# A change to a kernel

A Trainium2 kernel in raw Bass. Each change is traced through the code before it is run; then its result is given, and at the end why.

## The inputs

The reference program's inputs, by name, type and shape:

~~~text
x: float32 [1250, 1024]
src: int32 [20000]
dst: int32 [20000]
edge_weight: float32 [20000]
L0_gnn_wenc: float32 [500, 1024]
L0_gnn_benc: float32 [500]
L0_gnn_wdec: float32 [1024, 500]
L0_gnn_bdec: float32 [1024]
L0_gnn_conv_weight: float32 [500, 500]
L0_gnn_lin_weight: float32 [500, 500]
L0_ffn_rhs: float32 [1024, 1024]
L1_gnn_W1: float32 [1024, 512]
L1_gnn_b1: float32 [512]
L1_gnn_Wg: float32 [4, 1024, 1]
L1_gnn_bg: float32 [4, 1]
L1_ffn_W_r: float32 [1024, 1024]
L1_ffn_W_k: float32 [1024, 1024]
L1_ffn_W_v: float32 [1024, 1024]
L1_ffn_mu_r: float32 [1024]
L1_ffn_mu_k: float32 [1024]
~~~

## The kernel

This version passes the check below. Parts that the changes do not touch are left out, as marked.

~~~python
from contextlib import ExitStack
import concourse.bass as bass
from concourse import mybir
F32 = mybir.dt.float32
BF16 = mybir.dt.bfloat16
F32R = mybir.dt.float32r
I32 = mybir.dt.int32
I16 = mybir.dt.int16
ALU = mybir.AluOpType
ACT = mybir.ActivationFunctionType
AX = mybir.AxisListType
N, D, E = 1250, 1024, 20000
TN = 125
NT = N // TN
CH = E // TN
EMB = 500
MB = EMB // TN
KD = D // 128
H = 512
STEPS = 4
W = 22
NWIN = -(-N // W)
PADN = 1275
HALF = 512
MAGIC = float(3 << 22)
EPS = 1e-5
COLS = [(0, 418), (418, 416), (834, 416)]
RING = 5
PARTS = 3 * NT
SLOTS = 4
DENSE = 3 * MB * KD + NT * MB
X_PARTS = [(0, 1), (1, 2), (3, 7)]
GROUPS = [(0, 4), (4, 4), (8, 2)]
HALVES = 2
HT = NT // HALVES
HN = HT * TN
BLOCKS = 3 * KD
HP = HN + 1
HGROUPS = [(0, 314), (314, 312)]
REAL = [(0, 314), (314, 311)]
OPERAND = [0, 1, 1, 0]
MIX_AT = {5: (0, 1, 2), 6: (3, 4, 5), 7: (6, 7)}
STORES = [(0, 4), (4, 6), (6, 8)]
ARENA = 52360
SPLIT = 35744
def group_end(n):
    return KD * min(n + 1, 12) + MB * max(n + 1 - 12, 0)
def build(nc, x, src, dst, edge_w, wenc_t, benc, wdec_t, bdec, conv, lin_t, rhs, W1, b1, Wg, bg,
          W_ffn, mu_r, mu_k, out):
    with ExitStack() as ctx:
        def sem(name):
            return ctx.enter_context(nc.semaphore(name))
        def sb(name, shape, dt=F32):
            return ctx.enter_context(nc.sbuf_tensor(name, shape, dt))
        arena_low = sb("arena_low", [128, SPLIT])
        arena_high = sb("arena_high", [128, ARENA - SPLIT])
        arena_base = nc.sbuf_base - 4 * ARENA
        def own(name, off, shape, dt=F32R):
            return nc.alloc_sbuf_tensor_at(name, shape, dt, offset=arena_base + 4 * off)
        def aligned(off):
            return -(-off // 8) * 8
        def at(off, n, rows=TN):
            if off + n <= SPLIT:
                return arena_low[0:rows, off:off + n]
            return arena_high[0:rows, off - SPLIT:off - SPLIT + n]
        def tiles(off, a, b, rows=TN):
            return at(off, a * b, rows).rearrange("p (a b) -> p a b", b=b)
        edges = tiles(0, 2 * NT, PADN)
        counts = edges[:, NT:2 * NT, :]
        X = tiles(0, NT, D)
        o_tail = NT * D
        assert PADN >= N + W
        raw2 = [at(o_tail + b * D, D, 128) for b in range(2)]
        xT = tiles(o_tail, KD, TN, 128)
        o_a = aligned(2 * NT * PADN)
        xlnT = tiles(o_a, KD, N, 128)
        h2 = tiles(o_a, NT, EMB)
        qT = at(o_a, NT * KD * TN // 2, 128).bitcast(BF16).rearrange("p (t k n) -> p t k n", t=NT, k=KD)
        counts16 = at(NT * PADN, NT * N // 2).bitcast(I16).rearrange("p (s n) -> p s n", n=N)
        g_lo = own("g_lo", NT * PADN + NT * N // 2, [128, NT, H])
        g_hi = own("g_hi", o_a, [128, NT, H])
        o_b = aligned(o_a + NT * H)
        houtT = tiles(o_b, MB, N)
        state = own("state", o_b, [128, NT, H], F32)[0:TN]
        o_c = aligned(o_b + NT * H)
        assert o_c == SPLIT
        wenc = tiles(o_c, KD, EMB, 128)
        wdec = tiles(o_c, MB, D)
        w1 = tiles(o_c, KD, H, 128)
        m_scratch = own("m_scratch", o_c, [128, RING, 4 * TN], F32)
        o_hi = aligned(o_c + RING * 4 * TN)
        o_lo = aligned(o_hi + RING * 4 * TN)
        m_hi = own("m_hi", o_hi, [128, RING, 4 * TN])
        m_lo = own("m_lo", o_lo, [128, RING, 4 * TN])
        diag = tiles(o_lo + RING * 4 * TN, NT, TN)
        o_d = o_c + KD * H
        hT = tiles(o_d, MB, N)
        qR = at(o_d, KD * D // 2, 128).bitcast(BF16).rearrange("p (k n) -> p k n", k=KD)
        o_e = aligned(o_d + NT * H)
        xin = [at(o_e + b * D, D) for b in range(2)]
        y = [at(o_e + (2 + b) * D, D) for b in range(2)]
        convw = tiles(o_e, MB, EMB)
        linw = tiles(o_e + 2 * D, MB, EMB)
        raw1 = [at(o_e + b * D, D, 128) for b in range(2)]
        qtile = [at(o_e + b * D // 2, D // 2).bitcast(BF16) for b in range(2)]
        b1_row = at(o_e, H)
        tmp = [at(o_e + D + b * H, H) for b in range(2)]
        o_f = aligned(o_e + 4 * D)
        bdec_row = at(o_f, D)
        rs_row = at(o_f + D, D, 128)
# ... lines 111 to 114 left out
        def columns(i, k=1):
            return at(o_f + i * CH, k * CH)
# ... lines 117 to 126 left out
        win_hot = at(o_e + 2 * D + SLOTS * 252, SLOTS * NT * W // 2).bitcast(BF16).rearrange("p (b w) -> p b w", b=SLOTS)
        w_raw = [own(f"w_raw{b}", o_tail + b * D, [128, D], F32) for b in range(2)]
        o_xop = [aligned(o_tail + 2 * D), o_a]
        x_hi = [own(f"x_hi{b}", o_xop[b], [128, KD, HP]) for b in range(2)]
        x_lo = [own(f"x_lo{b}", aligned(o_xop[b] + KD * HP), [128, KD, HP]) for b in range(2)]
        o_mixed = aligned(o_xop[0] + 2 * KD * HP)
# ... lines 133 to 141 left out
        prod = [at(o_f + D + b * HN, HN, 128) for b in range(2)]
        assert o_mixed + 2 * HP <= o_w[0] and o_w[0] + D <= o_a
        assert o_xop[1] + 2 * KD * HP <= SPLIT and o_mixt + 2 * HN <= o_e + 2 * D
        assert aligned(o_e + 2 * D) + 2 * D <= o_f and o_w[1] + D <= ARENA
        ident = sb("ident", [128, 128])
        identb = sb("identb", [128, 128], BF16)
# ... lines 148 to 162 left out
        linv = sb("linv", [128, NT])
        magic = sb("magic", [128, 2])
        dot_a = sb("dot_a", [128, NT])
        dot_b = sb("dot_b", [128, NT])
        bias_b = sb("bias_b", [128, STEPS * NT])
        bg_row = sb("bg_row", [128, STEPS])
        mu = sb("mu", [128, 4, KD])
        ps = ctx.enter_context(nc.psum_tensor("ps", [128, 8, HALF], F32))
        def bank(i, n=HALF, rows=TN, o=0):
            return ps[0:rows, i, o:o + n]
        def tile_of(a, t):
            return a[:, bass.ds(t, 1), :].rearrange("p a d -> p (a d)")
        ld_edges, ld_enc, ld_conv, ld_lin, ld_dec = (sem("ld_edges"), sem("ld_enc"), sem("ld_conv"),
                                                       sem("ld_lin"), sem("ld_dec"))
        ld_x = [sem("ld_x0"), sem("ld_x1")]
        ld_X = [sem(f"ld_X{i}") for i in range(len(X_PARTS))]
        ld_raw1 = [sem("ld_raw1_0"), sem("ld_raw1_1")]
        ld_raw2 = [sem("ld_raw2_0"), sem("ld_raw2_1")]
        ld_w1, ld_b1, ld_small, ld_bdec = sem("ld_w1"), sem("ld_b1"), sem("ld_small"), sem("ld_bdec")
        ld_wg = [sem("ld_wg0"), sem("ld_wg1")]
        ld_block = [sem("ld_block0"), sem("ld_block1")]
        consts = sem("consts")
        matrices_zero, plain_ready, part01_ready, part2_ready, deg_rows = (
            sem("matrices_zero"), sem("plain_ready"), sem("part01_ready"), sem("part2_ready"), sem("deg_rows"))
        ln_var, ln_std, ln_step, ln_out = sem("ln_var"), sem("ln_std"), sem("ln_step"), sem("ln_out")
        turned, turned_out = sem("turned"), sem("turned_out")
        prep, prep_max, npass_set, window_set = sem("prep"), sem("prep_max"), sem("npass_set"), sem("window_set")
        hot_ready, chunk_sum, chunk_added, edges_done = (sem("hot_ready"), sem("chunk_sum"), sem("chunk_added"),
                                                         sem("edges_done"))
        deg_sum, deg_col, deg_root, dis_set = sem("deg_sum"), sem("deg_col"), sem("deg_root"), sem("dis_set")
        counts_set = sem("counts_set")
        mm, mm_out = sem("mm"), sem("mm_out")
        dec_mm, dec_out, xb_ready = sem("dec_mm"), sem("dec_out"), sem("xb_ready")
        rabs, rmax, rmax_all, rscale, rmul, rround, rq = (sem("rabs"), sem("rmax"), sem("rmax_all"), sem("rscale"), sem("rmul"),
                                                    sem("rround"), sem("rq"))
        q_step, q_rounded, q_turned, q_copied = sem("q_step"), sem("q_rounded"), sem("q_turned"), sem("q_copied")
        int_mm, int_scaled, x2_ready = sem("int_mm"), sem("int_scaled"), sem("x2_ready")
        g0_mm, g0_out, g0_added, dots = sem("g0_mm"), sem("g0_out"), sem("g0_added"), sem("dots")
        bias_set, diag_set, a_row, tanh_out = sem("bias_set"), sem("diag_set"), sem("a_row"), sem("tanh_out")
        m_set, hi_set, lo_set, g_hi_set, g_lo_set = (sem("m_set"), sem("hi_set"), sem("lo_set"), sem("g_hi_set"),
                                                     sem("g_lo_set"))
        slot_free, g_mm, g_out, x3_ready = sem("slot_free"), sem("g_mm"), sem("g_out"), sem("x3_ready")
        mu_set, part_mix, mix_set, x_hi_set, x_lo_set = (sem("mu_set"), sem("part_mix"), sem("mix_set"),
                                                         sem("x_hi_set"), sem("x_lo_set"))
        half_turned, half_copied, col_set = sem("half_turned"), sem("half_copied"), sem("col_set")
        zero_col = sem("zero_col")
        w_hi_set, w_lo_set, block_mm = sem("w_hi_set"), sem("w_lo_set"), sem("block_mm")
        relu_set = sem("relu_set")
        gate_set, act_set, act_hi_set, act_lo_set = (sem("gate_set"), sem("act_set"), sem("act_hi_set"),
                                                     sem("act_lo_set"))
        prod_set, turned_back, y_out = sem("prod_set"), sem("turned_back"), sem("y_out")
        stored = sem("stored")
        x_t = x.rearrange("(t p) d -> p t d", p=TN)
        out_t = out.rearrange("(t p) d -> p t d", p=TN)
        rhs_t = rhs.rearrange("(k p) n -> p k n", p=128)
        NG = 12 + NT + 12
        NM = STEPS * PARTS
        part_list = [(g, t0, cnt, s) for g, (t0, cnt) in enumerate(GROUPS) for s in range(NT)]
        block = ctx.enter_context(nc.Block())
        @block.sync
        def _(sp):
# ... lines 224 to 231 left out
            sp.dma_start(benc_c[0:TN, :], benc).then_inc(ld_enc, 16)
            sp.dma_start(bg_row[0:TN, :], bg.partition_broadcast(TN)).then_inc(ld_small, 16)
            sp.dma_start(mu[:, 0, :], mu_r).then_inc(ld_small, 16)
            sp.dma_start(mu[:, 1, :], mu_k).then_inc(ld_small, 16)
            sp.wait_ge(ln_out, NT)
            sp.dma_start(convw, conv.rearrange("(k p) m -> p k m", p=TN)).then_inc(ld_conv, 16)
            sp.wait_ge(edges_done, 1)
            sp.dma_start(linw, lin_t.rearrange("(k p) m -> p k m", p=TN)).then_inc(ld_lin, 16)
            sp.dma_start(bdec_row, bdec.partition_broadcast(TN)).then_inc(ld_bdec, 16)
            sp.wait_ge(mm, 12)
            sp.dma_start(wdec, wdec_t.rearrange("(k p) m -> p k m", p=TN)).then_inc(ld_dec, 16)
            sp.wait_ge(mm, 12 + NT)
            for k in range(KD):
                if k >= 2:
                    sp.wait_ge(rmax, k - 1)
                sp.dma_start(raw1[k % 2], rhs_t[:, k, :]).then_inc(ld_raw1[k % 2], 16)
            sp.wait_ge(mm, NG)
            for i, (t0, k) in enumerate(X_PARTS):
                sp.dma_start(X[:, t0:t0 + k, :], x_t[:, t0:t0 + k, :]).then_inc(ld_X[i], 16)
            for k in range(KD):
                if k >= 2:
                    sp.wait_ge(rq, k - 1)
                sp.dma_start(raw2[k % 2], rhs_t[:, k, :]).then_inc(ld_raw2[k % 2], 16)
            sp.wait_ge(dec_mm, 2 * NT)
            sp.dma_start(w1, W1.rearrange("(k p) m -> p k m", p=128)).then_inc(ld_w1, 16)
            sp.wait_ge(q_turned, NT)
            sp.dma_start(b1_row, b1.partition_broadcast(TN)).then_inc(ld_b1, 16)
            sp.wait_ge(xb_ready, NT)
            sp.dma_start(wg_row[0], Wg[0].partition_broadcast(TN)).then_inc(ld_wg[0], 16)
            sp.wait_ge(int_scaled, 2 * NT)
            sp.dma_start(wg_row[1], Wg[1].partition_broadcast(TN)).then_inc(ld_wg[1], 16)
            sp.wait_ge(g0_out, NT)
            for b in range(2):
                sp.dma_start(w_raw[b][:], W_ffn[b]).then_inc(ld_block[b], 16)
            for k in range(2, STEPS):
                sp.wait_ge(dots, 2 * NT * (k - 1))
                sp.dma_start(wg_row[k % 2], Wg[k].partition_broadcast(TN)).then_inc(ld_wg[k % 2], 16)
            def load_weights(half, first):
                with sp.Fori(first, BLOCKS - 1, 2) as i:
                    for b in range(2):
                        sp.wait_ge(w_lo_set, half * BLOCKS + i + b - 1)
                        sp.dma_start(w_raw[b][:], W_ffn[bass.ds(i + b, 1)].rearrange("a p m -> p (a m)")
                                     ).then_inc(ld_block[b], 16)
            def store(half, d0, d1):
                sp.wait_ge(y_out, 2 * (half * KD + d1))
                nodes, columns = slice(half * HT, (half + 1) * HT), slice(d0 * 128, d1 * 128)
                sp.dma_start(out_t[:, nodes, columns], X[:, nodes, columns]).then_inc(stored, 16)
            load_weights(0, 2)
# ... lines 280 to 285 left out
        def _(pool):
# ... lines 287 to 296 left out
            pool.iota(iota[:], [[1, NT * W]], base=0, channel_multiplier=0,
                      allow_small_or_imprecise_dtypes=True).then_inc(consts, 1)
            pool.iota(win_start[:], [[W, NWIN]], base=0, channel_multiplier=0,
                      allow_small_or_imprecise_dtypes=True).then_inc(consts, 1)
            pool.wait_ge(prep, 3)
            pool.partition_all_reduce(reduced, extremes, TN, bass.bass_isa.ReduceOp.max).then_inc(prep_max, 1)
# ... lines 303 to 313 left out
            pool.wait_ge(edges_done, 1)
            pool.tensor_tensor(deg_sum_rows, counts[:, 0, 0:N], counts[:, 1, 0:N], ALU.add).then_inc(deg_rows, 1)
            for s in range(2, NT):
                pool.wait_ge(deg_rows, s - 1)
                pool.tensor_tensor(deg_sum_rows, deg_sum_rows, counts[:, s, 0:N], ALU.add).then_inc(deg_rows, 1)
            pool.wait_ge(rmax, KD)
            pool.wait_ge(counts_set, 2)
            pool.partition_all_reduce(inv_row, rs_row, 128, bass.bass_isa.ReduceOp.absmax).then_inc(rmax_all, 1)
            pool.wait_ge(ld_bdec, 16)
            pool.wait_ge(rscale, 2)
            for t in range(NT):
                for i, (t0, _) in enumerate(X_PARTS):
                    if t == t0:
                        pool.wait_ge(ld_X[i], 16)
                pool.tensor_tensor(X[:, t, :], X[:, t, :], bdec_row, ALU.add).then_inc(xb_ready, 1)
                if t < KD:
                    pool.wait_ge(ld_raw2[t % 2], 16 * (t // 2 + 1))
                    pool.tensor_tensor(raw2[t % 2], raw2[t % 2], inv_row, ALU.mult).then_inc(rmul, 1)
            with pool.Fori(0, NT) as t:
                pool.wait_ge(g0_out, t + 1)
                xt = X[:, bass.ds(t, 1), 0:H].rearrange("p a d -> p (a d)")
                pool.tensor_tensor(xt, xt, tile_of(state, t), ALU.add).then_inc(g0_added, 1)
            def low_part(k, p):
                m = slice(0, part_list[p][2] * TN)
                pool.wait_ge(hi_set, k * PARTS + p + 1)
                pool.tensor_tensor(m_lo[0:TN, p % RING, m], m_scratch[0:TN, p % RING, m],
                                   m_hi[0:TN, p % RING, m].bitcast(F32), ALU.subtract).then_inc(lo_set, 1)
            def low_weights(i, b):
                pool.wait_ge(w_hi_set, i + 1)
                pool.tensor_tensor(w_lo[b][:], w_raw[b][:], w_hi[b][:].bitcast(F32), ALU.subtract).then_inc(w_lo_set, 1)
            def add_state(t):
                pool.wait_ge(g_out, (STEPS - 1) * NT + t + 1)
                pool.tensor_tensor(X[:, t, H:D], X[:, t, H:D], state[:, t, :], ALU.add).then_inc(x3_ready, 1)
            with pool.Fori(0, STEPS - 1) as k:
                for p in range(PARTS):
                    low_part(k, p)
            for b in range(2):
# ... lines 351 to 361 left out
        def _(dve):
            def stats(xt, n):
                dve.bn_stats(st[0:TN, 0:6], xt[:, 0:HALF]).then_inc(ln_step, 1)
                dve.bn_stats(st[0:TN, 6:12], xt[:, HALF:D]).then_inc(ln_step, 1)
                dve.wait_ge(ln_step, n * 3 + 2)
                dve.bn_aggr(mv[0:TN, :], st[0:TN, :]).then_inc(ln_var, 1)
                dve.wait_ge(ln_std, n + 1)
                dve.reciprocal(rstd[0:TN, :], std[0:TN, :]).then_inc(ln_step, 1)
                dve.wait_ge(ln_step, n * 3 + 3)
            def normalise(dst_ap, xt):
                dve.tensor_scalar(dst_ap, xt, mv[0:TN, 0:1], rstd[0:TN, :],
                                  ALU.subtract, ALU.mult).then_inc(ln_out, 1)
            dve.wait_ge(consts, 10)
            count = [0]
            def then(ins):
                count[0] += 1
                ins.then_inc(prep, 1)
                dve.wait_ge(prep, count[0])
# ... lines 380 to 414 left out
            def hots(c, b):
                dve.tensor_scalar(lo_hot[:, b, 3, 0:TN], iota[0:TN, 0:TN], src_lo[:, bass.ds(c, 1)], None,
                                  ALU.is_equal).then_inc(plain_ready, 1)
                dve.tensor_scalar(win_hot[:, b, :], iota[0:TN, :], key[:, bass.ds(c, 1)], None,
                                  ALU.is_equal).then_inc(hot_ready, 1)
            start_regs = [dve.alloc_register(f"start{b}") for b in range(SLOTS)]
            def windows_of(c, n):
                dve.reg_load(start_regs[0:n], base_i[0:1, bass.ds(c, n)])
                return [dve.snap(r, min_val=0, max_val=N - 1) for r in start_regs[0:n]]
            def add_chunk(start, b, i, first=False):
                dve.wait_ge(chunk_sum, i + 1)
                if not first:
                    dve.wait_ge(chunk_added, i)
                window = edges[:, :, bass.ds(start, W)]
                dve.tensor_tensor(window, bank(4 + b, 2 * NT * W).rearrange("p (a w) -> p a w", w=W),
                                  window, ALU.add).then_inc(chunk_added, 1)
# ... lines 431 to 434 left out
                def step(ins):
                    in_pass[0] += 1
                    ins.then_inc(window_set, 1)
                    dve.wait_ge(window_set, j * 9 + in_pass[0])
# ... lines 439 to 485 left out
            for t in range(NT):
# ... lines 487 to 498 left out
                dve.tensor_reduce(amax[0:TN, :], y[t % 2], AX.X, ALU.max,
                                  apply_absolute_value=True).then_inc(q_step, 1)
                dve.wait_ge(q_step, 3 * t + 1)
                dve.tensor_scalar(lscale[0:TN, t:t + 1], amax[0:TN, :], 1e-12, 1.0 / 127.0, ALU.max,
# ... lines 503 to 505 left out
            def dot_products(gt, k, t):
                for i, (dot, junk) in enumerate(((dot_a, tmp[0]), (dot_b, tmp[1]))):
                    dve.tensor_tensor_reduce(junk, gt, wg_row[k % 2][:, i * H:(i + 1) * H], 1.0, 0.0,
                                             ALU.mult, ALU.add, dot[0:TN, t:t + 1]).then_inc(dots, 1)
            def integer_tile(t):
                if t > 2:
                    dve.wait_ge(dots, 2 * t - 4)
                for h in range(2):
                    dve.wait_ge(int_mm, 2 * t + h + 1)
                    if t:
                        dve.wait_ge(x2_ready, 2 * t + h - 1)
                    dve.scalar_tensor_tensor(tmp[h], bank(h), lscale[0:TN, t:t + 1],
                                             rs_row[0:TN, h * HALF:(h + 1) * HALF], ALU.mult,
                                             ALU.mult).then_inc(int_scaled, 1)
                    dve.wait_ge(int_scaled, 2 * t + h + 1)
                    xh = X[:, t, h * HALF:(h + 1) * HALF]
                    dve.tensor_tensor(xh, xh, tmp[h], ALU.add).then_inc(x2_ready, 1)
                dve.wait_ge(x2_ready, 2 * t + 2)
                stats(X[:, t, :], t + 2 * NT)
                dve.wait_ge(turned, 2 * NT + 2 * t)
                normalise(y[1], X[:, t, :])
            def graph_input(t):
                dve.wait_ge(g0_mm, t + 1)
                dve.tensor_tensor(state[:, t, :], bank(4), b1_row, ALU.add).then_inc(g0_out, 1)
                dve.wait_ge(g0_out, t + 1)
                dve.wait_ge(x2_ready, 2 * min(t + 3, NT))
                dve.wait_ge(dots, 2 * t)
                dot_products(state[:, t, :], 0, t)
            dve.wait_ge(ld_wg[0], 16)
            dve.wait_ge(ld_b1, 16)
            dve.wait_ge(q_rounded, 2 * NT)
            integer_tile(0)
            integer_tile(1)
            for t in range(2, NT):
                integer_tile(t)
                graph_input(t - 2)
            graph_input(NT - 2)
            graph_input(NT - 1)
            def bias_and_diag(k, t0, cnt):
                dve.wait_ge(dots, 2 * (NT * k + t0 + cnt))
                dve.tensor_scalar(bias_b[0:TN, k * NT + t0:k * NT + t0 + cnt], dot_b[0:TN, t0:t0 + cnt], bg_row[0:TN, k:k + 1], None,
                                  ALU.add).then_inc(bias_set, 1)
                for t in range(t0, t0 + cnt):
                    dve.tensor_scalar(diag[:, t, :], ident[0:TN, 0:TN], dot_a[0:TN, t:t + 1], None,
                                      ALU.mult).then_inc(diag_set, 1)
            def matrix_part(k, p):
                g, t0, cnt, s = part_list[p]
                dve.wait_ge(tanh_out, k * PARTS + p + 1)
                m = m_scratch[0:TN, p % RING, 0:cnt * TN]
                dve.tensor_tensor(m, m, counts16[:, s, t0 * TN:(t0 + cnt) * TN], ALU.mult).then_inc(m_set, 1)
            def low_state(k, t):
                dve.wait_ge(g_hi_set, k * NT + t + 1)
                dve.scalar_tensor_tensor(g_lo[0:TN, t, :], state[:, t, :], dis_c[0:TN, t:t + 1],
                                         g_hi[0:TN, t, :].bitcast(F32), ALU.mult, ALU.subtract).then_inc(g_lo_set, 1)
            def new_state(k, g):
                t0, cnt = GROUPS[g]
                if k == 0 and g == 0:
                    dve.wait_ge(g0_added, NT)
                for t in range(t0, t0 + cnt):
                    if t < t0 + cnt - 1:
                        dve.wait_ge(g_mm, k * (NT - len(GROUPS)) + t - g + 1)
                    else:
                        dve.wait_ge(slot_free, k * PARTS + (g + 1) * NT)
                    dve.scalar_tensor_tensor(state[:, t, :], bank(t % 5), dis_c[0:TN, t:t + 1], state[:, t, :],
                                             ALU.mult, ALU.add).then_inc(g_out, 1)
            def next_inputs(k, g):
                t0, cnt = GROUPS[g]
                if k + 1 < STEPS:
                    dve.wait_ge(ld_wg[(k + 1) % 2], 16 * ((k + 1) // 2 + 1))
                    for t in range(t0, t0 + cnt):
                        dve.wait_ge(g_out, k * NT + t + 1)
                        dve.wait_ge(dots, 2 * ((k + 1) * NT + t))
                        dot_products(state[:, t, :], k + 1, t)
                    bias_and_diag(k + 1, t0, cnt)
            dve.wait_ge(ld_small, 48)
            for t0, cnt in GROUPS:
                bias_and_diag(0, t0, cnt)
# ... lines 583 to 597 left out
            def last_norm(c):
                dve.wait_ge(x3_ready, c + 1)
                stats(X[:, c, :], c + 3 * NT)
                if c:
                    dve.wait_ge(half_turned, 2 * c)
                normalise(yl, X[:, c, :])
            def mix(m):
                which, k = m // KD % 2, m % KD
                dve.wait_ge(part_mix, m + 1)
                if m >= 2:
                    dve.wait_ge(x_lo_set, m - 1)
                dve.scalar_tensor_tensor(mixed[m % 2][:, 0:HN], xl[:, k, 1:HN + 1], mu[:, which, k:k + 1], mixt[m % 2],
                                         ALU.mult, ALU.add).then_inc(mix_set, 1)
            def low_mix(m):
                k, b = m % KD, OPERAND[m // KD]
                dve.wait_ge(x_hi_set, m + 1)
                dve.tensor_tensor(x_lo[b][:, k, :], mixed[m % 2], x_hi[b][:, k, :].bitcast(F32),
                                  ALU.subtract).then_inc(x_lo_set, 1)
            def low_act(j):
                d, (c0, cn), b = j // 2 % KD, HGROUPS[j % 2], j // (2 * KD)
                dve.wait_ge(act_hi_set, j + 1)
                dve.tensor_tensor(x_lo[b][:, d, c0:c0 + cn], mixed[j % 2][:, 0:cn],
                                  x_hi[b][:, d, c0:c0 + cn].bitcast(F32), ALU.subtract).then_inc(act_lo_set, 1)
            def add_back(n):
                half, d = divmod(n, KD)
                dve.wait_ge(turned_back, n + 1)
                col = slice(d * 128, (d + 1) * 128)
                for t0, cnt, b in ((0, 4, 4), (4, HT - 4, 5)):
                    xt = X[:, half * HT + t0:half * HT + t0 + cnt, col]
                    dve.tensor_tensor(xt, xt, bank(b, cnt * 128).rearrange("p (t f) -> p t f", t=cnt),
                                      ALU.add).then_inc(y_out, 1)
# ... lines 629 to 678 left out
        def _(act):
            def root(n):
                act.wait_ge(ln_var, n + 1)
                act.activation(std[0:TN, :], mv[0:TN, 1:2], ACT.Sqrt, bias=eps[0:TN, :]).then_inc(ln_std, 1)
            act.wait_ge(consts, 10)
            for t in range(NT):
                root(t)
                for half in range(2):
                    act.wait_ge(turned, 2 * t + half + 1)
                    act.activation(xlnT[:, 4 * half:4 * half + 4, t * TN:(t + 1) * TN],
                                   bank(2 * (t % 2) + half, 4 * TN, 128).rearrange("p (k n) -> p k n", k=4),
                                   ACT.Copy).then_inc(turned_out, 1)
            def weigh(c, b, i):
                act.wait_ge(plain_ready, i + 1)
                for p in range(2):
                    last = act.activation(lo_hot[:, b, p, 0:TN], lo_hot[:, b, 3, 0:TN], ACT.Copy,
                                          scale=w_part[:, p, bass.ds(c, 1)])
                last.then_inc(part01_ready, 1)
            def group_out(n):
                act.wait_ge(mm, n + 1)
                if n < 12:
                    c0, cn = COLS[n // MB]
                    m = n % MB
                    act.activation(hT[:, m, c0:c0 + cn], bank(n % 4, cn), ACT.Sigmoid,
                                   bias=benc_c[0:TN, m:m + 1]).then_inc(mm_out, 1)
                else:
                    act.activation(h2[:, n - 12, :], bank(n % 4, EMB), ACT.Copy).then_inc(mm_out, 1)
            act.wait_ge(ld_enc, 32)
            n = 0
# ... lines 708 to 722 left out
            for m in range(MB):
                if m == 1:
                    act.wait_ge(deg_col, 1)
                    act.activation(deg_c[0:TN, :], deg_c[0:TN, :], ACT.Sqrt).then_inc(deg_root, 1)
                for i, (c0, cn) in enumerate(COLS):
                    if m == 0:
                        for k in range(3 * i, min(3 * i + 3, KD)):
                            act.wait_ge(ld_raw1[k % 2], 16 * (k // 2 + 1))
                            act.activation(raw1[k % 2], raw1[k % 2], ACT.Abs).then_inc(rabs, 1)
                    act.wait_ge(mm, n + 1)
                    act.activation(houtT[:, m, c0:c0 + cn], bank(n % 4, cn), ACT.Copy).then_inc(mm_out, 1)
                    n += 1
            def round_tile(t):
                b = t % 2
                act.wait_ge(q_step, 3 * t + 3)
                act.activation(y[b], y[b], ACT.Identity, bias=magic[0:TN, 0:1],
                               scale=linv[0:TN, t:t + 1]).then_inc(q_rounded, 1)
                act.wait_ge(q_rounded, 2 * t + 1)
                if t >= 2:
                    act.wait_ge(q_turned, t - 1)
                act.activation(qtile[b], y[b], ACT.Identity, bias=magic[0:TN, 1:2]).then_inc(q_rounded, 1)
            def round_rhs(k):
                act.wait_ge(rmul, k + 1)
                act.activation(raw2[k % 2], raw2[k % 2], ACT.Identity, bias=magic[:, 0:1]).then_inc(rround, 1)
                act.wait_ge(rround, k + 1)
                act.activation(qR[:, k, :], raw2[k % 2], ACT.Identity, bias=magic[:, 1:2]).then_inc(rq, 1)
            def q_copy(t):
                act.wait_ge(q_turned, t + 1)
                turned_q = ps[:, 4, :].bitcast(BF16)[:, 0:KD * 126].rearrange("p (k n) -> p k n", k=KD)
                act.activation(qT[:, t, :, :], turned_q[:, :, 0:TN], ACT.Copy).then_inc(q_copied, 1)
            root(NT)
            for t in range(NT):
                round_tile(t)
                if t + 1 < NT:
                    root(t + NT + 1)
                if t < KD:
                    round_rhs(t)
                q_copy(t)
            def x_copy(t, first=False):
                for half in range(2):
                    if not first:
                        act.wait_ge(g0_mm, t)
                    act.wait_ge(turned, 2 * NT + 2 * t + half + 1)
                    act.activation(xT[:, 4 * half:4 * half + 4, :],
                                   bank(2 + half, 4 * TN, 128).rearrange("p (k n) -> p k n", k=4),
                                   ACT.Copy).then_inc(turned_out, 1)
            act.wait_ge(rq, KD)
            root(2 * NT)
            root(2 * NT + 1)
            x_copy(0, first=True)
            with act.Fori(1, NT - 1) as t:
                root(t + 2 * NT + 1)
                x_copy(t)
            x_copy(NT - 1)
            def high_weights(i):
                if i >= 2:
                    act.wait_ge(block_mm, 2 * (i - 1))
                act.wait_ge(ld_block[i % 2], 16 * (i // 2 + 1))
                act.activation(w_hi[i % 2][:], w_raw[i % 2][:], ACT.Copy).then_inc(w_hi_set, 1)
            def high_part(k, p, first):
                m = slice(0, part_list[p][2] * TN)
                if p >= RING or not first:
                    act.wait_ge(slot_free, k * PARTS + p - RING + 1)
                act.wait_ge(m_set, k * PARTS + p + 1)
                act.activation(m_hi[0:TN, p % RING, m], m_scratch[0:TN, p % RING, m], ACT.Copy).then_inc(hi_set, 1)
            def step(k, first):
                for p, (g, t0, cnt, s) in enumerate(part_list):
                    if g == 0:
                        if not first:
                            act.wait_ge(g_out, k * NT + s - NT + 1)
                            act.wait_ge(slot_free, k * PARTS + s - NT + 1)
                        act.activation(g_hi[0:TN, s, :], state[:, s, :], ACT.Copy,
                                       scale=dis_c[0:TN, s:s + 1]).then_inc(g_hi_set, 1)
                        for i, (first_source, _) in enumerate(GROUPS):
                            if s == first_source:
                                act.wait_ge(bias_set, k * len(GROUPS) + i + 1)
                    if s == 0:
                        act.wait_ge(a_row, k * len(GROUPS) + g + 1)
                    if p >= RING or not first:
                        act.wait_ge(lo_set, k * PARTS + p - RING + 1)
                    act.activation(m_scratch[0:TN, p % RING, 0:cnt * TN], bank(5 + g, cnt * TN), ACT.Tanh,
# ... lines 804 to 813 left out
            def half_copy(c):
                j = c % HT
                for i in range(2):
                    act.wait_ge(half_turned, 2 * c + i + 1)
                    act.activation(xl[:, 4 * i:4 * i + 4, 1 + j * TN:1 + (j + 1) * TN],
                                   bank(6 + i, 4 * TN, 128).rearrange("p (k n) -> p k n", k=4),
                                   ACT.Copy).then_inc(half_copied, 1)
            def mix_term(m):
                which, k = m // KD % 2, m % KD
                if m >= 2:
                    act.wait_ge(mix_set, m - 1)
                act.activation(mixt[m % 2], xl[:, k, 0:HN], ACT.Copy,
                               scale=mu[:, 2 + which, k:k + 1]).then_inc(part_mix, 1)
            def high_mix(m):
                k, b = m % KD, OPERAND[m // KD]
                act.wait_ge(mix_set, m + 1)
                act.activation(x_hi[b][:, k, :], mixed[m % 2], ACT.Copy).then_inc(x_hi_set, 1)
            root(3 * NT)
            act.wait_ge(slot_free, NM)
# ... lines 833 to 846 left out
            for half in range(HALVES):
# ... lines 848 to 864 left out
                def high_act(j):
                    d, (c0, cn) = j // 2 % KD, HGROUPS[j % 2]
                    act.wait_ge(act_set, j + 1)
                    act.activation(x_hi[half][:, d, c0:c0 + cn], mixed[j % 2][:, 0:cn],
                                   ACT.Copy).then_inc(act_hi_set, 1)
                for j in range(first, first + 2 * KD):
                    if j % 2 == 0:
# ... lines 872 to 882 left out
                for d in range(KD):
# ... lines 884 to 887 left out
                    if half == 0:
                        if d == 0:
                            act.wait_ge(mix_set, 2 * KD)
                            act.activation(xl[:, :, 0], xl[:, :, HN], ACT.Copy).then_inc(col_set, 1)
                            act.wait_ge(col_set, 2)
                        if d < HT:
# ... lines 894 to 900 left out
        def _(pe):
            def turn(tile, banks, done):
                for half in range(2):
                    for k in range(4):
                        f = 4 * half + k
                        t = pe.transpose(bank(banks[half], TN, 128, k * TN), tile[:, f * 128:(f + 1) * 128],
                                         ident[0:TN, 0:TN])
                    t.then_inc(done, 1)
            pe.wait_ge(consts, 10)
            for t in range(NT):
                b = t % 2
                pe.wait_ge(ln_out, t + 1)
                if t >= 2:
                    pe.wait_ge(turned_out, 2 * t - 2)
                turn(y[b], (2 * b, 2 * b + 1), turned)
            def chunk_product(b, i):
                pe.wait_ge(part01_ready, i + 1)
                pe.wait_ge(part2_ready, i + 1)
                pe.wait_ge(hot_ready, i + 1)
                for p in range(3):
                    pe.matmul(bank(4 + b, NT * W), lo_hot[:, b, p, 0:TN], win_hot[:, b, :],
                              start=(p == 0), stop=(p == 2), skip_group_check=True)
                pe.matmul(bank(4 + b, NT * W, TN, NT * W), lo_hot[:, b, 3, 0:TN], win_hot[:, b, :],
                          start=False, stop=True, skip_group_check=True).then_inc(chunk_sum, 1)
            def dense_product(i):
                if i < 12 * KD:
# ... lines 927 to 929 left out
                    if i == 0:
                        pe.wait_ge(ld_enc, 32)
                        pe.wait_ge(turned_out, 2 * NT)
                    if k == 0 and n >= 4:
                        pe.wait_ge(mm_out, n - 3)
                    last = pe.matmul(bank(n % 4, cn), wenc[:, k, m * TN:(m + 1) * TN],
                                     xlnT[:, k, c0:c0 + cn], start=(k == 0), stop=(k == KD - 1))
                    if k == KD - 1:
                        last.then_inc(mm, 1)
                else:
                    t, k = divmod(i - 12 * KD, MB)
# ... lines 941 to 948 left out
                    if k == MB - 1:
                        last.then_inc(mm, 1)
            for c in range(CH):
                if c >= SLOTS:
# ... lines 953 to 964 left out
            def degrees():
                pe.wait_ge(deg_rows, NT - 1)
                for t in range(NT):
                    last = pe.matmul(bank(4, 1, TN, t), deg_sum_rows[:, t * TN:(t + 1) * TN], ones[0:TN, 0:1],
                                     start=True, stop=True, skip_group_check=True)
                last.then_inc(deg_sum, 1)
            pe.wait_ge(edges_done, 1)
            n = 12 + NT
            pe.wait_ge(mm_out, n)
            for m in range(MB):
                for i, (c0, cn) in enumerate(COLS):
# ... lines 976 to 981 left out
                    for k in range(MB):
                        last = pe.matmul(bank(n % 4, cn), linw[:, k, m * TN:(m + 1) * TN], hT[:, k, c0:c0 + cn],
                                         start=False, stop=(k == MB - 1))
                    last.then_inc(mm, 1)
                    n += 1
                    if (m, i) == (1, 0):
                        degrees()
            def turn_q(t):
                pe.wait_ge(q_rounded, 2 * t + 2)
                if t:
                    pe.wait_ge(q_copied, t)
                for f in range(KD):
                    last = pe.transpose(ps[:, 4, :].bitcast(BF16)[:, f * 126:f * 126 + TN],
                                        qtile[t % 2][:, f * 128:(f + 1) * 128], identb[0:TN, 0:TN])
                last.then_inc(q_turned, 1)
            pe.wait_ge(ld_dec, 16)
            pe.wait_ge(mm_out, NG)
            for t in range(NT):
                for h in range(2):
                    if t >= 2:
                        pe.wait_ge(dec_out, 2 * (t - 2) + h + 1)
                    for k in range(MB):
                        last = pe.matmul(bank(2 * (t % 2) + h), houtT[:, k, t * TN:(t + 1) * TN],
                                         wdec[:, k, h * HALF:(h + 1) * HALF], start=(k == 0), stop=(k == MB - 1))
                    last.then_inc(dec_mm, 1)
                if t:
                    turn_q(t - 1)
            turn_q(NT - 1)
            def integer_product(t):
                pe.wait_ge(q_copied, t + 1)
                pe.wait_ge(int_scaled, 2 * t)
                for h in range(2):
                    for k in range(KD):
                        lhs = qT[:, bass.ds(t, 1), k, :].rearrange("p t n -> p (t n)")
                        last = pe.matmul(bank(h), lhs, qR[:, k, h * HALF:(h + 1) * HALF],
                                         start=(k == 0), stop=(k == KD - 1))
                    last.then_inc(int_mm, 1)
            def graph_input(t, first=False):
                pe.wait_ge(turned_out, 2 * NT + 2 * t + 2)
                if not first:
                    pe.wait_ge(g0_out, t)
                for k in range(KD):
                    last = pe.matmul(bank(4), xT[:, k, :], w1[:, k, :], start=(k == 0), stop=(k == KD - 1))
                last.then_inc(g0_mm, 1)
            def turn_x(t):
                pe.wait_ge(ln_out, 2 * NT + t + 1)
                pe.wait_ge(turned_out, 2 * NT + 2 * t)
                turn(y[1], (2, 3), turned)
            pe.wait_ge(rq, KD)
            pe.wait_ge(dec_out, 2 * NT)
            integer_product(0)
            integer_product(1)
            turn_x(0)
            pe.wait_ge(ld_w1, 16)
            integer_product(2)
            graph_input(0, first=True)
            turn_x(1)
            with pe.Fori(3, NT) as t:
                integer_product(t)
                graph_input(t - 2)
                turn_x(t - 1)
            graph_input(NT - 2)
            turn_x(NT - 1)
            graph_input(NT - 1)
            def target_row(k, g, first):
                t0, cnt = GROUPS[g]
                pe.wait_ge(diag_set, k * NT + t0 + cnt)
                if not first:
                    pe.wait_ge(tanh_out, (k - 1) * PARTS + (g + 1) * NT)
                for d in range(cnt):
                    last = pe.matmul(bank(5 + g, TN, TN, d * TN), ones[0:TN, 0:TN], diag[:, t0 + d, :],
                                     start=True, stop=True, skip_group_check=True)
                last.then_inc(a_row, 1)
            def group_sums(k, g, first):
                t0, cnt = GROUPS[g]
                for s in range(NT):
# ... lines 1058 to 1061 left out
                    for d in range(cnt):
                        t = t0 + d
                        if s == 0 and (t >= 5 or not first):
                            pe.wait_ge(g_out, k * NT + t - 4)
                        m = slice(d * TN, (d + 1) * TN)
                        for i, (lhs, rhs_s) in enumerate(((m_hi, g_hi), (m_hi, g_lo), (m_lo, g_hi))):
                            last = pe.matmul(bank(t % 5), lhs[0:TN, slot, m], rhs_s[0:TN, s, :],
                                             start=(s == 0 and i == 0), stop=(s == NT - 1 and i == 2))
                        if s == NT - 1 and d < cnt - 1:
                            last.then_inc(g_mm, 1)
                    last.then_inc(slot_free, 1)
            pe.wait_ge(g0_out, NT)
            for g in range(len(GROUPS)):
                target_row(0, g, True)
            group_sums(0, 0, True)
            group_sums(0, 1, True)
# ... lines 1078 to 1085 left out
            def turn_half(c):
                pe.wait_ge(ln_out, c + 3 * NT + 1)
                if c:
                    pe.wait_ge(half_copied, 2 * c)
                turn(yl, (6, 7), half_turned)
            def block(i, b, operand, bank_free, ready):
                pe.wait_ge(w_lo_set, i + 1)
                for g, (c0, cn) in enumerate(HGROUPS):
                    pe.wait_ge(*bank_free(g))
                    for k in range(KD):
# ... lines 1096 to 1098 left out
                        for j, (lhs, rhs_s) in enumerate(((w_hi, x_hi), (w_hi, x_lo), (w_lo, x_hi))):
                            last = pe.matmul(bank(2 * b + g, cn, 128), lhs[b][:, w],
                                             rhs_s[operand][:, k, c0:c0 + cn],
                                             start=(k == 0 and j == 0), stop=(k == KD - 1 and j == 2))
                    last.then_inc(block_mm, 1)
            def blocks(base, operand, out, count, before, ready):
                for d in range(2):
                    block(base + d, d, operand, lambda g: before(d, g), ready if d == 0 else None)
                with pe.Fori(2, KD - 1, 2) as d:
                    for b in range(2):
                        block(base + d + b, b, operand, lambda g: (out, count + 2 * (d + b - 2) + g + 1), None)
            def turn_back(n):
                pe.wait_ge(prod_set, 2 * n + 2)
                if n:
                    pe.wait_ge(y_out, 2 * n)
                for t in range(HT):
                    last = pe.transpose(bank(4 + t // 4, 128, TN, (t % 4) * 128),
                                        prod[n % 2][:, t * TN:(t + 1) * TN], ident[:, :])
                last.then_inc(turned_back, 1)
            pe.wait_ge(tanh_out, NM)
            for c in range(HT):
# ... lines 1120 to 1122 left out
                def banks_before(d, g):
                    if half == 0:
                        return g_out, STEPS * NT
                    return prod_set, count - 3 + 2 * d + g
# ... lines 1127 to 1131 left out
                    def value_banks(g):
                        if d < 2:
                            return relu_set, count + 2 * (KD - 2 + d) + g + 1
                        return prod_set, count + 2 * (d - 2) + g + 1
# ... lines 1136 to 1142 left out
def kernel(x, src, dst, edge_weight, L0_gnn_wenc, L0_gnn_benc, L0_gnn_wdec, L0_gnn_bdec, L0_gnn_conv_weight,
# ... lines 1144 to 1148 left out
    def chunks(a):
        return np.asarray(a).reshape(CH, TN).T
    def blocks(a, p):
        return np.asarray(a).reshape(-1, p).T
    def output_blocks(w):
        return np.asarray(w).reshape(KD, 128, KD, 128).transpose(0, 3, 2, 1).reshape(KD, 128, D)
# ... lines 1155 to 1166 left out
    args = {k: nc.dram_tensor(f"in_{k}", v.shape, mybir.dt.from_np(v.dtype), kind="ExternalInput").ap()
            for k, v in arrays.items()}
    args["out"] = nc.dram_tensor("out_x", (N, D), F32, kind="ExternalOutput").ap()
# ... lines 1170 to 1173 left out
~~~

## The check

Each version is built for the chip and then run in the instruction-level simulator with its race detector on. The run must end, and the outputs must be finite and agree with the reference within bounds. A version can fail by a data race, a semaphore race, a deadlock, NaN or inf, wrong values, a read of memory that it has not written, or a refusal by the build. The simulator fills memory that was never written with NaN and refuses most reads of bytes that still belong to an earlier tile.

## Change 1, to the kernel above

~~~diff
--- before.py
+++ after.py
@@ -71,7 +71,8 @@
         o_tail = NT * D
         assert PADN >= N + W
         raw2 = [at(o_tail + b * D, D, 128) for b in range(2)]
-        xT = tiles(o_tail, KD, TN, 128)
+        x1_hi = own("x1_hi", o_tail, [128, KD, TN])
+        x1_lo = own("x1_lo", aligned(o_tail + KD * TN), [128, KD, TN])
         o_a = aligned(2 * NT * PADN)
         xlnT = tiles(o_a, KD, N, 128)
         h2 = tiles(o_a, NT, EMB)
@@ -87,6 +88,8 @@
         wenc = tiles(o_c, KD, EMB, 128)
         wdec = tiles(o_c, MB, D)
         w1 = tiles(o_c, KD, H, 128)
+        w1_hi = own("w1_hi", NT * PADN + NT * N // 2, [128, KD, H])
+        w1_lo = own("w1_lo", o_c, [128, KD, H])
         m_scratch = own("m_scratch", o_c, [128, RING, 4 * TN], F32)
         o_hi = aligned(o_c + RING * 4 * TN)
         o_lo = aligned(o_hi + RING * 4 * TN)
@@ -178,7 +181,8 @@
         ld_X = [sem(f"ld_X{i}") for i in range(len(X_PARTS))]
         ld_raw1 = [sem("ld_raw1_0"), sem("ld_raw1_1")]
         ld_raw2 = [sem("ld_raw2_0"), sem("ld_raw2_1")]
-        ld_w1, ld_b1, ld_small, ld_bdec = sem("ld_w1"), sem("ld_b1"), sem("ld_small"), sem("ld_bdec")
+        ld_w1 = [sem("ld_w1_0"), sem("ld_w1_1")]
+        ld_b1, ld_small, ld_bdec = sem("ld_b1"), sem("ld_small"), sem("ld_bdec")
         ld_wg = [sem("ld_wg0"), sem("ld_wg1")]
         ld_block = [sem("ld_block0"), sem("ld_block1")]
         consts = sem("consts")
@@ -196,6 +200,7 @@
         rabs, rmax, rmax_all, rscale, rmul, rround, rq = (sem("rabs"), sem("rmax"), sem("rmax_all"), sem("rscale"), sem("rmul"),
                                                     sem("rround"), sem("rq"))
         q_step, q_rounded, q_turned, q_copied = sem("q_step"), sem("q_rounded"), sem("q_turned"), sem("q_copied")
+        w1_hi_set, w1_lo_set, x1_lo_set = sem("w1_hi_set"), sem("w1_lo_set"), sem("x1_lo_set")
         int_mm, int_scaled, x2_ready = sem("int_mm"), sem("int_scaled"), sem("x2_ready")
         g0_mm, g0_out, g0_added, dots = sem("g0_mm"), sem("g0_out"), sem("g0_added"), sem("dots")
         bias_set, diag_set, a_row, tanh_out = sem("bias_set"), sem("diag_set"), sem("a_row"), sem("tanh_out")
@@ -253,7 +258,10 @@
                     sp.wait_ge(rq, k - 1)
                 sp.dma_start(raw2[k % 2], rhs_t[:, k, :]).then_inc(ld_raw2[k % 2], 16)
             sp.wait_ge(dec_mm, 2 * NT)
-            sp.dma_start(w1, W1.rearrange("(k p) m -> p k m", p=128)).then_inc(ld_w1, 16)
+            for i in range(2):
+                sp.dma_start(w1[:, 4 * i:4 * i + 4, :],
+                             W1[i * HALF:(i + 1) * HALF, :].rearrange("(k p) m -> p k m", p=128)
+                             ).then_inc(ld_w1[i], 16)
             sp.wait_ge(q_turned, NT)
             sp.dma_start(b1_row, b1.partition_broadcast(TN)).then_inc(ld_b1, 16)
             sp.wait_ge(xb_ready, NT)
@@ -329,6 +337,10 @@
                 if t < KD:
                     pool.wait_ge(ld_raw2[t % 2], 16 * (t // 2 + 1))
                     pool.tensor_tensor(raw2[t % 2], raw2[t % 2], inv_row, ALU.mult).then_inc(rmul, 1)
+            for k in range(KD):
+                pool.wait_ge(w1_hi_set, k + 1)
+                pool.tensor_tensor(w1_lo[:, k, :], w1[:, k, :], w1_hi[:, k, :].bitcast(F32),
+                                   ALU.subtract).then_inc(w1_lo_set, 1)
             with pool.Fori(0, NT) as t:
                 pool.wait_ge(g0_out, t + 1)
                 xt = X[:, bass.ds(t, 1), 0:H].rearrange("p a d -> p (a d)")
@@ -531,15 +543,25 @@
                 dve.wait_ge(x2_ready, 2 * min(t + 3, NT))
                 dve.wait_ge(dots, 2 * t)
                 dot_products(state[:, t, :], 0, t)
+            def low_input(t):
+                for half in range(2):
+                    dve.wait_ge(turned_out, 2 * NT + 2 * t + half + 1)
+                    part = slice(4 * half, 4 * half + 4)
+                    dve.tensor_tensor(x1_lo[:, part, :],
+                                      bank(2 + half, 4 * TN, 128).rearrange("p (k n) -> p k n", k=4),
+                                      x1_hi[:, part, :].bitcast(F32), ALU.subtract).then_inc(x1_lo_set, 1)
             dve.wait_ge(ld_wg[0], 16)
             dve.wait_ge(ld_b1, 16)
             dve.wait_ge(q_rounded, 2 * NT)
             integer_tile(0)
             integer_tile(1)
+            low_input(0)
             for t in range(2, NT):
                 integer_tile(t)
                 graph_input(t - 2)
+                low_input(t - 1)
             graph_input(NT - 2)
+            low_input(NT - 1)
             graph_input(NT - 1)
             def bias_and_diag(k, t0, cnt):
                 dve.wait_ge(dots, 2 * (NT * k + t0 + cnt))
@@ -763,9 +785,12 @@
                     if not first:
                         act.wait_ge(g0_mm, t)
                     act.wait_ge(turned, 2 * NT + 2 * t + half + 1)
-                    act.activation(xT[:, 4 * half:4 * half + 4, :],
+                    act.activation(x1_hi[:, 4 * half:4 * half + 4, :],
                                    bank(2 + half, 4 * TN, 128).rearrange("p (k n) -> p k n", k=4),
                                    ACT.Copy).then_inc(turned_out, 1)
+            for k in range(KD):
+                act.wait_ge(ld_w1[k // 4], 16)
+                act.activation(w1_hi[:, k, :], w1[:, k, :], ACT.Copy).then_inc(w1_hi_set, 1)
             act.wait_ge(rq, KD)
             root(2 * NT)
             root(2 * NT + 1)
@@ -1020,19 +1045,24 @@
                 pe.wait_ge(turned_out, 2 * NT + 2 * t + 2)
                 if not first:
                     pe.wait_ge(g0_out, t)
+                pe.wait_ge(x1_lo_set, 2 * t + 2)
                 for k in range(KD):
-                    last = pe.matmul(bank(4), xT[:, k, :], w1[:, k, :], start=(k == 0), stop=(k == KD - 1))
+                    for i, (lhs, w) in enumerate(((x1_hi, w1_hi), (x1_hi, w1_lo), (x1_lo, w1_hi))):
+                        last = pe.matmul(bank(4), lhs[:, k, :], w[:, k, :], start=(k == 0 and i == 0),
+                                         stop=(k == KD - 1 and i == 2))
                 last.then_inc(g0_mm, 1)
-            def turn_x(t):
+            def turn_x(t, first=False):
                 pe.wait_ge(ln_out, 2 * NT + t + 1)
-                pe.wait_ge(turned_out, 2 * NT + 2 * t)
+                if not first:
+                    pe.wait_ge(turned_out, 2 * NT + 2 * t)
+                    pe.wait_ge(x1_lo_set, 2 * t)
                 turn(y[1], (2, 3), turned)
             pe.wait_ge(rq, KD)
             pe.wait_ge(dec_out, 2 * NT)
             integer_product(0)
             integer_product(1)
-            turn_x(0)
-            pe.wait_ge(ld_w1, 16)
+            turn_x(0, first=True)
+            pe.wait_ge(w1_lo_set, KD)
             integer_product(2)
             graph_input(0, first=True)
             turn_x(1)
~~~

### Trace

1. The diff, in order.
   - Layout: `xT` goes. `x1_hi` is placed at word 10240 and `x1_lo` at `aligned(11240)`, each `[128, 8, 125]` in F32R. `w1_hi` is at 12750 + 6250 = 19000 and `w1_lo` at `o_c`, each `[128, 8, 512]`.
   - Semaphores: `ld_w1` becomes a pair. `w1_hi_set`, `w1_lo_set` and `x1_lo_set` are new.
   - sync: W1 arrives in two DMAs of four k-blocks.
   - pool: eight subtractions write `w1_lo`, before the `g0_added` loop.
   - vector: `low_input(t)` reads banks 2 and 3 and `x1_hi`, and writes `x1_lo`. It is called ten times.
   - scalar: `x_copy` writes `x1_hi`. Eight copies of `w1` into `w1_hi` come before `wait_ge(rq, KD)`.
   - tensor: `graph_input` issues 24 matmuls into bank 4. `turn_x` gains a wait, and its first call drops one. `w1_lo_set` replaces `ld_w1`.

2. Words of the new x operands. `x1_hi` is 10240..11240. 11240 is a multiple of 8, so `x1_lo` is 11240..12240. `raw2` is 10240..11264 and 11264..12288, so `x1_lo` now overlaps `raw2[1]` too. Could `x1_lo` be written while `raw2[1]` is still read? The last readers are `round_rhs` activations that raise `rq`. Scalar waits `rq, KD` before `x_copy(0)`, and `low_input(0)` waits for that copy's `turned_out`. The pool's multiply precedes through `rmul`. Ordered.

3. Later owner of those words: `w_raw` (10240..12288), loaded after `sp.wait_ge(g0_out, NT)`. `g0_out` 10 follows `g0_mm` 10, which follows the last matmuls reading `x1_hi` and `x1_lo`. Ordered.

4. Words of `w1_hi`: 19000..23096. X ends at 10240, `counts16` ends at 12750 + 6250 = 19000 exactly, and `o_a` is 25504, so `qT`, `state` and `houtT` lie above. The old `counts` span 12750..25500 and do cover it. Are they dead? Pool waits `counts_set, 2` before `rmax_all`, then `rscale`, then raises `rmul`. `round_rhs(7)` waits `rmul` 8, and scalar's `w1_hi` copies follow it in its stream. The conversion itself is left out, but `rscale, 2` is the gate printed. `degrees` reads come before tensor's `turn_q`, hence before `q_copy`'s waits.

5. The places of `inv_row` and `deg_sum_rows` are left out. If `inv_row` sat in the freed part of `counts`, its printed reader is pool's multiply, whose eighth increment scalar has met. Its scaling precedes pool's `rscale` wait. Nothing printed reads either afterwards.

6. The next owner of 19000 is `g_lo`, up to 24120, written by vector's `low_state`. Vector has by then waited `g0_mm` 10 in `graph_input(9)`, so the last read of `w1_hi` is over. `m_scratch` and `m_hi` over `w1_lo` are written after `a_row`, which tensor issues after `g0_out` 10. Both close.

7. `w1` and `w1_lo` share 35744..39840; 39840 is `o_d`, where `qR` begins, so nothing spills. `wdec` held these words until `dec_mm` 20, which sync awaits. DMA 0 fills k 0..3 from rows 0..511 and DMA 1 fills k 4..7 from rows 512..1023, each with its own semaphore waited at the full 16. Scalar copies block k, and pool waits `w1_hi_set, k + 1` before overwriting it in place. The subtraction is elementwise with identical input and output patterns, and other k are disjoint. Tensor waits `w1_lo_set` 8, which carries all the `w1_hi` writes with it. The lost `ld_w1` wait is subsumed.

8. `low_input` by hand. t = 0: waits `turned_out` 21 and reads bank 2, then 22 and bank 3; `x1_lo_set` reaches 2. Could scalar and vector meet in one bank? Scalar's read of bank 2 has completed at 21, and it moves to bank 3; vector enters bank 3 only at 22. The Trainium skill's page on PSUM makes even two reads of one bank and quadrant a collision, so this order matters, and it holds. Scalar's next `x_copy` waits `turned` from `turn_x(t+1)`, which waits `x1_lo_set` 2(t+1). Tensor cannot overwrite banks 2 and 3 under vector for the same reason.

9. `turn_x(0, first=True)` drops `turned_out` 20. Tensor met that same value at `pe.wait_ge(turned_out, 2 * NT)` in the encoder, and `dec_out` 20 protects the decoder's use of the banks. `x1_lo_set, 0` would be empty. Nothing is lost.

10. Reuse of the x operands. Scalar's `x_copy(t)` waits `g0_mm, t`. Tensor's `graph_input(t-1)` had waited `x1_lo_set` 2t, so vector's read of `x1_hi` is over as well. Vector's write of `x1_lo` for t follows `turned_out` 20 + 2t + 1, itself after `g0_mm` t. Covered on both sides.

11. Is there a cycle at the start? Scalar's `w1_hi` loop needs the loads, which need `dec_mm` 20 and `raw2` traffic already served; pool has left its t loop. Vector does tile 0, then tile 1, whose normalise needs `turned` 22 from `turn_x(0)`. `low_input(0)` needs `x_copy(0)`, after `root(21)`, which tile 1's statistics feed. Tensor does product 2 after `w1_lo_set` 8, then `graph_input(0)` with `x1_lo_set` 2, then `turn_x(1)`. Vector's tile 2 normalise needs `turned` 24, and `low_input(0)` stands before it. It moves.

12. Middle trip, tensor t = 5: product 5 (needs `int_scaled` 10), `graph_input(3)` (`x1_lo_set` 8, `g0_out` 3), `turn_x(4)` (`ln_out` 25, `x1_lo_set` 8). Vector has done tile 4, `graph_input(2)` and `low_input(3)` before tile 5. `low_input(3)` needs `x_copy(3)`, behind `root(24)`, which tile 4's statistics feed. Agrees.

13. End: vector runs tile 9, `graph_input(7)`, `low_input(8)`, `graph_input(8)`, `low_input(9)`, `graph_input(9)`. Tensor runs `graph_input(8)` (`x1_lo_set` 18, `g0_out` 8), `turn_x(9)` (`ln_out` 30, `x1_lo_set` 18), then `graph_input(9)` (20). `x_copy(9)` needs `g0_mm` 9 and `turned` 40. All values are reached, with no leftover.

14. Operand rules. Vector takes one PSUM tensor and one SBUF tensor; pool touches SBUF only; bank 4 receives 512 fp32, one bank. The stationary operand is 125 columns, as in `group_sums`, and the moving one is 512. `start` is true only at k = 0, i = 0 and `stop` only at k = 7, i = 2: one group in bank 4. High and low parts have F32R destinations, and the high parts are read as F32 by bitcast when subtracted.

15. Values: hi·hi + hi·lo + lo·hi omits only lo·lo, a second-order term, the same split as in the graph and the blocks. The subtraction takes the fp32 original from PSUM, not a rounded copy. No bound looks threatened.

16. Weighing: no fault was found. The riskiest new access is `w1_hi` over the former `counts`, closed by pool's `rscale, 2` passed on through `rmul`. Next is vector's second read of banks 2 and 3, closed by `pe.wait_ge(x1_lo_set, 2 * t)`. The unseen layout lines leave some doubt. The forecast is a pass.

Verdict before the run: it passes the check (chance of passing: 87 in 100).

### Result

The version passed the check.

## Why change 1 passed

A near version failed with a semaphore race:

~~~text
SemaphoreRace: Activation (I-3570) waits for semaphore $114 ld_w1 >= 16, which can be met by SP (I-139) (incremented it to 16) and also by SP (I-146) (incremented it to 128): on hardware the wait may pass after either.
~~~

From that version to this one:

~~~diff
--- before.py
+++ after.py
@@ -182,5 +182,6 @@
         ld_raw1 = [sem("ld_raw1_0"), sem("ld_raw1_1")]
         ld_raw2 = [sem("ld_raw2_0"), sem("ld_raw2_1")]
-        ld_w1, ld_b1, ld_small, ld_bdec = sem("ld_w1"), sem("ld_b1"), sem("ld_small"), sem("ld_bdec")
+        ld_w1 = [sem("ld_w1_0"), sem("ld_w1_1")]
+        ld_b1, ld_small, ld_bdec = sem("ld_b1"), sem("ld_small"), sem("ld_bdec")
         ld_wg = [sem("ld_wg0"), sem("ld_wg1")]
         ld_block = [sem("ld_block0"), sem("ld_block1")]
@@ -258,6 +259,8 @@
                 sp.dma_start(raw2[k % 2], rhs_t[:, k, :]).then_inc(ld_raw2[k % 2], 16)
             sp.wait_ge(dec_mm, 2 * NT)
-            for k in range(KD):
-                sp.dma_start(w1[:, k, :], W1[k * 128:(k + 1) * 128, :]).then_inc(ld_w1, 16)
+            for i in range(2):
+                sp.dma_start(w1[:, 4 * i:4 * i + 4, :],
+                             W1[i * HALF:(i + 1) * HALF, :].rearrange("(k p) m -> p k m", p=128)
+                             ).then_inc(ld_w1[i], 16)
             sp.wait_ge(q_turned, NT)
             sp.dma_start(b1_row, b1.partition_broadcast(TN)).then_inc(ld_b1, 16)
@@ -787,5 +790,5 @@
                                    ACT.Copy).then_inc(turned_out, 1)
             for k in range(KD):
-                act.wait_ge(ld_w1, 16 * (k + 1))
+                act.wait_ge(ld_w1[k // 4], 16)
                 act.activation(w1_hi[:, k, :], w1[:, k, :], ACT.Copy).then_inc(w1_hi_set, 1)
             act.wait_ge(rq, KD)
~~~

The easiest place to break was scalar's read of `w1` while W1 is still arriving in pieces. Here each piece has its own semaphore: `ld_w1[i]` receives one DMA's 16, and `act.wait_ge(ld_w1[k // 4], 16)` guards blocks 0 to 3 with the first and 4 to 7 with the second. No other DMA can meet either wait.

The near version issued eight DMAs onto one `ld_w1` and waited `16 * (k + 1)`. The message names the first of these waits, `ld_w1 >= 16`, met by SP I-139 (to 16) or by I-146 (to 128, the eighth DMA). The deciding rule is in the message, and the Trainium skill's page on DMA gives the hardware ground: DMAs in flight are not ordered across engines, so later ones' engine completions can fill the count before the first has landed.

Downstream, pool overwrites block k in place only after `pool.wait_ge(w1_hi_set, k + 1)`, and tensor waits `w1_lo_set, KD`. In banks 2 and 3, vector follows scalar through `turned_out`, and tensor's next turn waits `x1_lo_set, 2 * t`. How the near version behaves on a chip is not run.

The trace in hindsight. The forecast was right. Step 7 decided it: each half of W1 has "its own semaphore waited at the full 16", which is just what the near version lacked. Recounted: `w1_hi` 19000..23096, `w1` 35744..39840, and the tensor waits for t = 5 and the last trips all agree with the code. Step 16 ranked the reuse of the `counts` words as riskiest, not the W1 load. Step 5 and part of step 4 rested on left-out lines for the places of `inv_row` and `deg_sum_rows` and for the `counts16` conversion; the pass settles that doubt for the simulator only.

To carry over. When one load is split into several DMAs so that a consumer can start early, check that every increment a wait does not count is ordered after that wait or after the increments it counts, since DMAs in flight may fill a shared count out of order.
